# Layer with top-k cross-attention, state-space mixing, self-attention and routed experts

A Trainium2 kernel in raw Bass, and a series of changes to it. Each change is traced through the code, then its result is given.

Each engine runs its own program, and named semaphores order the engines, the DMAs and the reuse of one large SBUF buffer `AR` and of the eight banks of `PS`. After the attention and state-space stages, tokens are scattered to `xrows` by expert slot, loaded back as `XG`, transposed into `XET` (whose first `FIRST` columns come from one-hot products instead), and passed through 16 experts taken as `NPAIR` = 8 pairs. For a pair the tensor engine runs `pair_up` into banks 4 to 6 and `pair_down` into bank `m % 2` (64 full rows per expert) and bank 2 (16 tail rows per expert), while the scalar engine applies GELU and copies results into `Y` and `YT`. Pairs 0 to 6 are stored to `yrows` under `st_y0` and `st_y1` and gathered into `GA` by the gpsimd engine. The last pair stays on chip and is combined by one-hot products with `OWM` and `OWT`, counted by `last_ps`.

## The inputs

The reference program's inputs, by name, type and shape:

~~~text
x: float32 [4, 128, 512]
ctx_768: float32 [4, 2048, 384]
mask_BxS_bf1: bool [4, 128]
mask_BxS2_bf1: bool [4, 2048]
L0_xattn_Wq: float32 [512, 128]
L0_xattn_Wk: float32 [384, 128]
L0_xattn_Wv: float32 [384, 512]
L0_xattn_W_film_in: float32 [512, 1024]
L0_xattn_b_film_in: float32 [1024]
L0_xattn_W_film_out: float32 [512, 1024]
L0_xattn_b_film_out: float32 [1024]
L0_xattn_g_norm_in: float32 [512]
L0_xattn_b_norm_in: float32 [512]
L0_xattn_g_norm_out: float32 [512]
L0_xattn_b_norm_out: float32 [512]
L0_xattn_g_ffn: float32 [512]
L0_xattn_b_ffn: float32 [512]
L0_xattn_W1: float32 [512, 2048]
L0_xattn_b1: float32 [2048]
L0_xattn_W2: float32 [2048, 512]
L0_xattn_b2: float32 [512]
L0_xattn_log_dt: float32 [512]
L0_xattn_A_re: float32 [512, 64]
L0_xattn_A_im: float32 [512, 64]
L0_xattn_C_re: float32 [512, 64]
L0_xattn_C_im: float32 [512, 64]
L0_xattn_D_skip: float32 [512]
L0_xattn_mod_gate: float32 []
L0_attn_Wq: float32 [512, 512]
L0_attn_Wk: float32 [512, 512]
L0_attn_Wv: float32 [512, 512]
L0_attn_Wo: float32 [512, 512]
L0_ffn_gate_w: float32 [16, 512]
L0_ffn_w1: float32 [16, 512, 1024]
L0_ffn_w2: float32 [16, 1024, 512]
~~~

## The kernel

This version passes the check below. Parts that the changes do not touch are left out, as marked.

~~~python
import math
from contextlib import ExitStack
import numpy as np
import concourse.bass as bass
from concourse import mybir
P = 128
B, T, D = 4, 128, 512
G, DV = 2048, 384
XH, DH = 4, 32
TOPK = 32
NCH = 32
NST = 64
HID = 4 * D
NH = 16
E, F, CAP = 16, 1024, 80
KD = D // P
KV = DV // P
GC, GT = G // 512, G // P
NT = B * XH
LA, LB = 8, 16
SCALE = 1.0 / math.sqrt(DH)
EPS = 1e-5
MASKED = -1.0e30
TAKEN = -3.0e38
ROUND = float(1.5 * 2 ** 23)
TWO_PI = 6.283185
NSLOT = E * CAP
NROW = NSLOT + 2 * B * T
NXC = NSLOT // P
NPAIR, ROWS, TAIL = E // 2, 64, CAP - 64
FIRST = 2 * CAP + TAIL
XCH = [1] + [min((2 * CAP * (m + 1) + TAIL - 1) // P + 1, NXC) for m in range(1, NPAIR)] + [NXC]
GRP = [3 + 3 * m + XCH[m] - XCH[0] for m in range(NPAIR + 1)]
UP = [max(2 * m - 1, 0) for m in range(NPAIR)]
DOWN = [min(2 * m + 2, 2 * NPAIR - 1) for m in range(NPAIR)]
NPH, NSC = NT // 2, 5
VECS = ("b2", "g_out", "b_out")
PROJ = [("v", 0), ("v", 1), ("v", 2), ("q", 0), ("k", 0), ("v", 3)] + [(a, u) for u in range(1, 4) for a in "qk"]
PROJ_BANK = [6, 7, 6, 7, 6, 7, 6, 7, 6, 7, 6, 7]
CONST = {}
# ... lines 41 to 46 left out
NCONST = _at
NEAR = CONST["fxa"][0]
def shape_constants():
    c = np.zeros((P, NCONST), np.float32)
    def put(name, a):
        at, w = CONST[name]
        c[:, at:at + w] = a
# ... lines 54 to 85 left out
def sums_until(i):
    return 3 * (i // XH) + max(i % XH, 1)
def build(nc, I, out, xrows, yrows, kdram):
    fp32, bf16, u32, u8 = mybir.dt.float32, mybir.dt.bfloat16, mybir.dt.uint32, mybir.dt.uint8
    ALU, ACT, AX = mybir.AluOpType, mybir.ActivationFunctionType, mybir.AxisListType
    ctx = ExitStack()
    with ctx:
        def sb(name, shape, dt=fp32):
            return ctx.enter_context(nc.sbuf_tensor(name, shape, dt))
        class Sems(dict):
            def __missing__(self, name):
                self[name] = ctx.enter_context(nc.semaphore(name))
                return self[name]
        S_ = Sems()
        X = sb("X", [P, B, D])
        XT = sb("XT", [P, B, D])
        TT = sb("TT", [P, KD, D])
        QT = sb("QT", [P, B * T])
        CST = sb("CST", [P, NCONST])
        KA = sb("KA", [P, D])
        KP = sb("KP", [P, D])
        KB = sb("KB", [P, D])
        WQ = sb("WQ", [P, KD, P])
        WK = sb("WK", [P, KV, P])
        CCT = sb("CCT", [P, KV, B * T])
        CC = sb("CC", [P, DV])
        MU8 = sb("MU8", [P, G], u8)
        MROW = sb("MROW", [P, G], bf16)
        ONEB = sb("ONEB", [P, P], bf16)
        V32 = sb("V32", [P, 4, TOPK])
        FL = sb("FL", [P, 4])
        FQ = sb("FQ", [32, 4])
        SELB = sb("SELB", [P, B], bf16)
        FT = sb("FT", [32, 32])
        FTT = sb("FTT", [32, 32])
        FM = sb("FM", [1, 1], u32)
        EV = sb("EV", [P, TOPK])
        SM = sb("SM", [P, 4, 4])
        BN = sb("BN", [P, B, 6])
        MV = sb("MV", [P, B, 2])
        VE = sb("VE", [P, B])
        RS = sb("RS", [P, B])
        TM8 = sb("TM8", [P, B], u8)
        TM = sb("TM", [P, B])
        MG = sb("MG", [P, 1])
        DSK = sb("DSK", [P, KD])
        B1 = sb("B1", [P, HID // P])
        GFF = sb("GFF", [P, KD])
        BFF = sb("BFF", [P, KD])
# ... lines 135 to 138 left out
        PR = sb("PR", [P, B, E])
# ... lines 140 to 142 left out
        OH = sb("OH", [P, B, 2, E])
        PICK = sb("PICK", [P, B, E], bf16)
        TRIB = sb("TRIB", [P, P], bf16)
        RT = sb("RT", [P, B, E])
        RF = sb("RF", [P, B, E])
        R2 = sb("R2", [P, B, 2])
        SL = sb("SL", [P, B, 2])
        SLU = sb("SLU", [P, B, 2], u32)
        WT2 = sb("WT2", [P, B, 2])
        WS = sb("WS", [P, B, 4])
        EV3 = sb("EV3", [P, 1])
        GWT = sb("GWT", [P, KD, E])
        SCU = sb("SCU", [P, B, 2], u32)
        SC2 = sb("SC2", [P, B, 2])
        OKW = sb("OKW", [P, B, 2])
        LW = sb("LW", [P, B, 2])
        LS = sb("LS", [P, B, 2])
        IDB = sb("IDB", [P, P], bf16)
        CMB = sb("CMB", [P, P], bf16)
        WM = sb("WM", [P, 4, B])
        AR_W = 37888
        AR = sb("AR", [P, AR_W])
# ... lines 165 to 173 left out
        CTX = at(0, GT, DV)
        CXT = [at(6144, KV, 512), at(7680, KV, 512), at(0, KV, 512), at(1536, KV, 512)]
        KT = [at(9216, G), at(11264, G)]
        SC = [at(13312 + 2048 * n, G) for n in range(NSC)]
        W = [at(23552, G), X[:, :, :].rearrange("p b d -> p (b d)")]
        DS = TT[:, :, :].rearrange("p k d -> p (k d)")
        AT = at(25600, GT, P)
        XW = at(25600, G)
        ABC = at(25600, 4, D)
        SA = [at(31744 + 512 * n, D) for n in range(4)] + [CCT[:, n, :] for n in range(3)] \
            + [TT[:, n, :] for n in range(3)] + [at(31744 + 512 * n, D) for n in range(2)]
        ZT = at(27648, LB, P)
        MGN = at(29696, LB, P)
        PM = at(31744, P, LA)
        PW = at(32768, P, LA)
        AL, UT, A1, A2 = (at(33792 + 512 * n, D) for n in range(4))
        ZA = at(35840, P, LA)
        MA = at(36864, P, LA)
        KRAW = QT[:, :].rearrange("p (a b) -> p a b", b=P)
        KTD, DTE, RDEN = KA, KA, KP
        CAND = [KA[:, n * 256:(n + 1) * 256].rearrange("p (a b) -> p a b", b=8) for n in range(2)]
        RD = KP[:, :].rearrange("p (a b) -> p a b", b=LB)
        GRPS = P // 16
        GD = KB[:, :]
        WV = at(11264, KV, D)
        WFI = [at(6144 + 2 * D * k, 2 * D) for k in range(KD)]
        WFO = [at(o, 2 * D) for o in (19456, 20480, 13312, 14336)]
        G_IN, B_IN = at(10240, D), at(10752, D)
        BFI, BFO = at(29696, 2, D), at(30720, 2, D)
        CTT, XL = at(15360, KD, B * T), at(17408, B, D)
        U, US = [at(35840 + 512 * n, D) for n in range(4)], at(35328, D)
        GEL = at(0, HID // P, B * T)
        VEC = {n: at(11264 + 512 * k, D) for k, n in enumerate(VECS)}
        W1 = at(21504, KD, HID)
        W2 = at(29696, HID // P, D)
        WTR = at(21504, 4, KD, D)
        QA, KS, VA = at(29696, KD, B * T), at(31744, KD, B * T), at(33792, B, D)
        PB = at(35840, 4, B * T)
        PBT = at(13824, 4, B * T)
        ARC, AO = at(9728, B * T), at(19456, KD, B * T)
        ZRO = at(5632, D)
        XG = at(15872, NXC, D)
        XET = at(8192, KD, NSLOT + TAIL)
        EW = [at(0, 2, KD * F), at(29696, 2, KD * F), at(21504, 2, KD * F)]
        EW1 = [w.rearrange("p a (k n) -> p a k n", k=KD) for w in EW]
        EW2 = [w.rearrange("p a (k n) -> p a k n", k=F // P) for w in EW]
        GA = at(15872, B, 2, D)
        H, HTL = CCT[:, 0:2, :].rearrange("p a b -> p (a b)"), CCT[:, 2, :]
        HT = TT[:, 0:2, :].rearrange("p a (b c) -> p (a b) c", c=P)
        HTT = TT[:, 2, :].rearrange("p (a b) -> p a b", b=P)
        YT = [TT[:, 3, 0:256], TT[:, 3, 256:512]]
        Y = [XT[:, 0, :], XT[:, 1, :]]
        OWM, OWT = XT[:, 2, :], [XT[:, 3, :], KA[:, :]]
        OHF = at(13824, B, FIRST)
        OHM = KP[:, :].rearrange("p (a b) -> p a b", b=P)
        OHT = [v[:, :].rearrange("p (a b) -> p a b", b=P) for v in (KB, QT)]
        def c(name, rows=P):
            o, w = CONST[name]
            return CST[0:rows, o:o + w]
        ident = c("ident")
        PS = ctx.enter_context(nc.psum_tensor("PS", [P, 8, 512], fp32))
        block = ctx.enter_context(nc.Block())
        class Chain:
            def __init__(self, eng, name):
                self.eng, self.sem, self.n = eng, S_[name], 0
            def __call__(self, ins):
                self.n += 1
                ins.then_inc(self.sem, 1)
                self.eng.wait_ge(self.sem, self.n)
        @block.sync
        def _(eng):
            def load(dst, src, sem):
                eng.dma_start(dst, src).then_inc(S_[sem], 16)
            ctxv = I["ctx"].rearrange("b (j p) d -> b p j d", p=P)
            cxtv = I["ctxT"].rearrange("b (j p) g -> b p j g", p=P)
            def load_ctxT(n):
                b, k = divmod(n, GC)
                load(CXT[n if n < 4 else n % 2], cxtv[b, :, :, k * 512:k * 512 + 512],
                     f"ld_cxt{n if n < 4 else n % 2}")
            def load_ctx(b):
                for k in range(GC):
                    load(CTX[:, 4 * k:4 * k + 4, :], ctxv[b, :, 4 * k:4 * k + 4, :], f"ld_ctx{k}")
# ... lines 256 to 333 left out
            def load_half(s):
                for x in range(2):
                    if s in UP:
                        load(EW1[s % 3][:, x, :, :], w1v[2 * UP.index(s) + x], f"ld_e{s % 3}")
                    else:
                        load(EW2[s % 3][:, x, :, :], w2v[2 * DOWN.index(s) + x], f"ld_e{s % 3}")
# ... lines 340 to 348 left out
            for h in range(NXC // 2):
                lo = max(2 * h, 1)
                load(XG[:, lo:2 * h + 2, :], xgv[:, lo:2 * h + 2, :], f"ld_xg{h}")
            for s in range(3, 2 * NPAIR):
                if s - 3 in UP:
                    eng.wait_ge(S_["m1_ps"], UP.index(s - 3) + 1)
                else:
                    eng.wait_ge(S_["m2_ps"], DOWN.index(s - 3) + 1)
                load_half(s)
            for b in range(B):
# ... lines 359 to 362 left out
        def _(eng):
            link = Chain(eng, "pool_chain")
            def rstd(n, lo=0, hi=B):
                eng.wait_ge(S_["var"], n)
                eng.tensor_tensor(RS[:, lo:hi], VE[:, lo:hi], c("mhalf")[:, lo:hi], ALU.pow).then_inc(S_["rstd"], 1)
            def add_head(i):
# ... lines 369 to 372 left out
                if h == 1:
                    if b:
                        eng.wait_ge(S_["at_ps"], 4 * b)
                    else:
                        eng.wait_ge(S_["q_ps"], 2)
                    for half in (slice(0, G // 2), slice(G // 2, G)):
                        last = eng.tensor_tensor(DS[:, half], W[0][:, half], W[1][:, half], ALU.add)
                    last.then_inc(S_["added"], 1)
                else:
                    eng.wait_ge(S_["added"], sums_until(i) - 1)
                    for half in (slice(0, G // 2), slice(G // 2, G)):
                        last = eng.tensor_tensor(DS[:, half], DS[:, half], W[i % 2][:, half], ALU.add)
                    last.then_inc(S_["added"], 1)
            def fractions(q):
                eng.wait_ge(S_["whole"], q + 1)
                eng.tensor_tensor(ZA, ZA, MA, ALU.subtract).then_inc(S_["frac"], 1)
                for half in (slice(0, LB // 2), slice(LB // 2, LB)):
                    last = eng.tensor_tensor(ZT[:, half, :], ZT[:, half, :], MGN[:, half, :], ALU.subtract)
                last.then_inc(S_["frac"], 1)
# ... lines 392 to 401 left out
            def powers(q):
                eng.wait_ge(S_["swap"], 32 * (q + 1))
                a1, a2 = (v[:, q * P:(q + 1) * P].unsqueeze(2).broadcast_to([P, P, LA]) for v in (A1, A2))
                link(eng.tensor_tensor(PM, PM, a1, ALU.mult))
                link(eng.tensor_tensor(PW, PW, a2, ALU.mult))
                eng.tensor_tensor(PM, PM, PW, ALU.subtract).then_inc(S_["powers"], 1)
            def gains(b):
                eng.wait_ge(S_["xn"], b + 1)
                link(eng.tensor_tensor(XL[:, b, :], XL[:, b, :], G_IN, ALU.mult))
                eng.tensor_tensor(XL[:, b, :], XL[:, b, :], B_IN, ALU.add).then_inc(S_["xlg"], 1)
# ... lines 412 to 482 left out
                rstd(8 + 2 * b, b, b + 1)
                rstd(9 + 2 * b, b, b + 1)
            for b in range(B):
                rstd(16 + b, b, b + 1)
            eng.wait_ge(S_["st_zero"], 16)
            eng.wait_ge(S_["slots"], 1)
            for b in range(B):
                for k in range(2):
                    eng.indirect_dma_start(xrows, bass.IndirectOffsetOnAxis(ap=SCU[:, b, k:k + 1], axis=0),
                                           XL[:, b, :], None).then_inc(S_["st_x"], 16)
            eng.wait_ge(S_["gslots"], 1)
            eng.wait_ge(S_["xg_ps"], NXC - 1)
            eng.wait_ge(S_["st_y0"], 16 * 6 * (NPAIR // 2))
            eng.wait_ge(S_["st_y1"], 16 * 6 * (NPAIR // 2 - 1))
            for b in range(B):
                if b == B // 2:
                    eng.wait_ge(S_["m2_ps"], NPAIR)
                for k in range(2):
                    eng.indirect_dma_start(GA[:, b, k, :], None, yrows, bass.IndirectOffsetOnAxis(
                        ap=SLU[:, b, k:k + 1], axis=0)).then_inc(S_[f"ld_g{b}"], 16)
        @block.scalar
        def _(eng):
            link = Chain(eng, "act_chain")
            def columns(b, bank, ps, done):
                eng.wait_ge(S_[ps], b + 1)
                eng.activation(TT[:, :, b * T:(b + 1) * T], PS[:, bank, :].rearrange("p (a b) -> p a b", b=T),
                               ACT.Copy).then_inc(S_[done], 1)
            def context_keys(b, chunks):
                for k in chunks:
                    n = GC * b + k
                    eng.wait_ge(S_["kt_ps"], n + 1)
                    if k == 0 and b >= 2:
                        eng.wait_ge(S_["s_ps"], 2 * GC * (b - 1))
                    eng.activation(KT[b % 2][:, k * 512:(k + 1) * 512], PS[:, 4 + n % 2, :], ACT.Copy)\
                       .then_inc(S_["kt_sb"], 1)
            def scores(m, chunks):
                for k in chunks:
                    n = GC * m + k
                    eng.wait_ge(S_["s_ps"], n + 1)
                    for j in range(2):
                        i = 2 * m + j
                        if k == 0 and i >= NSC:
                            eng.wait_ge(S_["masked"], i - NSC + 1)
                        eng.activation(SC[i % NSC][:, k * 512:(k + 1) * 512], PS[:, 2 * (k % 2) + j, :], ACT.Copy)\
                           .then_inc(S_["s_sb"], 1)
            def exponentials(m):
                eng.wait_ge(S_["topk"], m + 1)
                pair = [(i, V32[:, i % 4, :], SM[:, i % 4, :]) for i in (2 * m, 2 * m + 1)]
                for i, v, a in pair:
                    link(eng.activation(a[:, 0:1], v[:, 0:1], ACT.Copy, scale=-SCALE))
                for i, v, a in pair:
                    link(eng.activation(EV[:, :], v, ACT.Exp, bias=a[:, 0:1], scale=SCALE, accum_out=a[:, 1:2]))
# ... lines 535 to 543 left out
            def attended_rows(b, part):
                for k in part:
                    eng.wait_ge(S_["at_ps"], 4 * b + k + 1)
                    if b and k == 0:
                        eng.wait_ge(S_["cc_ps"], b)
                    eng.activation(AT[:, 4 * k:4 * k + 4, :], PS[:, 5 + k % 2, :]
                                   .rearrange("p (a b) -> p a b", b=P), ACT.Copy).then_inc(S_["at_sb"], 1)
            def attended(b):
                eng.wait_ge(S_["cc_ps"], b + 1)
                eng.activation(CC[:, :], PS[:, 6, 0:DV], ACT.Copy, scale=TM[:, b:b + 1]).then_inc(S_["cc_sb"], 1)
                eng.wait_ge(S_["cct_ps"], b + 1)
                eng.activation(CCT[:, :, b * T:(b + 1) * T], PS[:, 6, 0:DV].rearrange("p (a b) -> p a b", b=P),
                               ACT.Copy).then_inc(S_["cct_sb"], 1)
            def lag_turns(q):
                ut = UT[:, q * P:(q + 1) * P]
                if q:
                    eng.wait_ge(S_["g_ps"], q)
                for k in range(LA):
                    eng.activation(ZA[:, :, k], ut, ACT.Identity, bias=c("off1"), scale=float(LB * k))
            def step_turns(q):
                ut = UT[:, q * P:(q + 1) * P]
                for k in range(LB):
                    last = eng.activation(ZT[:, k, :], ut, ACT.Identity, bias=c("off1"), scale=float(k))
                last.then_inc(S_["turn"], 1)
            def powers(q):
# ... lines 569 to 578 left out
                last.then_inc(S_["trig"], 1)
            def text_columns(b, bank):
                eng.wait_ge(S_["tr_ps"], b + 1)
                eng.activation(TT[:, :, b * T:(b + 1) * T], PS[:, bank, :].rearrange("p (a b) -> p a b", b=T),
                               ACT.Copy).then_inc(S_["tr_sb"], 1)
            eng.wait_ge(S_["ld_x"], 16)
            eng.dma_start(DTE[:, :], I["log_dt"].partition_broadcast(P)).then_inc(S_["ld_dt"], 16)
# ... lines 586 to 593 left out
            eng.wait_ge(S_["q_ps"], 1)
            eng.activation(QT[:, 0:T], PS[:, 6, 0:T], ACT.Copy).then_inc(S_["q_sb"], 1)
            eng.wait_ge(S_["ut"], 1)
            lag_turns(0)
# ... lines 598 to 608 left out
            for m in range(NPH + 1):
# ... lines 610 to 630 left out
                else:
# ... lines 632 to 638 left out
                    if m == 0:
                        for b in range(1, B):
                            text_columns(b, (5, 7)[b % 2])
                        eng.wait_ge(S_["q_ps"], 2)
                        eng.activation(QT[:, T:B * T], PS[:, 6, T:B * T], ACT.Copy).then_inc(S_["q_sb"], 1)
                    if m == 2:
                        eng.wait_ge(S_["ld_small"], 16 * 7)
                        link(eng.activation(TM[:, :], TM8[:, :], ACT.Copy))
                    if 2 <= q < 4:
                        attended(q - 2)
# ... lines 649 to 652 left out
            for k in range(KD):
                eng.wait_ge(S_["ct_ps"], k + 1)
                eng.activation(CTT[:, k, 0:3 * T], PS[:, k, 0:3 * T], ACT.Copy, scale=MG[:, 0:1])\
                   .then_inc(S_["ct_sb"], 1)
            eng.wait_ge(S_["ld_bf"], 32)
            for v in (BFI, BFO):
                eng.activation(v[:, 0, :], v[:, 0, :], ACT.Identity, bias=c("one"), scale=MG[:, 0:1])\
                   .then_inc(S_["gate"], 1)
                eng.activation(v[:, 1, :], v[:, 1, :], ACT.Copy, scale=MG[:, 0:1]).then_inc(S_["gate"], 1)
            attended_rows(3, range(4))
            attended(3)
            eng.wait_ge(S_["kt2_ps"], 1)
            eng.activation(KTD[:, :], PS[:, 5, :], ACT.Copy).then_inc(S_["ktd"], 1)
            eng.wait_ge(S_["ct_ps"], KD + 1)
            eng.activation(CTT[:, :, 3 * T:B * T], PS[:, 0, :].rearrange("p (a b) -> p a b", b=T),
                           ACT.Copy, scale=MG[:, 0:1]).then_inc(S_["ct_sb"], 1)
            eng.wait_ge(S_["spec_ps"], 1)
            for dst, bank in ((KA, 4), (KP, 5), (KB, 7)):
                eng.activation(dst[:, :], PS[:, bank, :], ACT.Copy).then_inc(S_["spec"], 1)
            def ffn_columns(b):
                eng.wait_ge(S_["th_ps"], b + 1)
                for k in range(KD):
                    last = eng.activation(TT[:, k, b * T:(b + 1) * T], PS[:, 5, k * P:(k + 1) * P], ACT.Identity,
                                          bias=BFF[:, k:k + 1], scale=GFF[:, k:k + 1])
                last.then_inc(S_["th_sb"], 1)
# ... lines 678 to 686 left out
            def projected(n):
                a, u = PROJ[n]
                dst = {"q": QA, "k": KS, "v": VA}[a]
                eng.wait_ge(S_["qkv_ps"], n + 1)
                eng.activation(dst[:, u, :], PS[:, PROJ_BANK[n], :], ACT.Copy).then_inc(S_["qkv_sb"], 1)
            def exponents(u):
                for j in range(4):
                    eng.wait_ge(S_["a_shift"], 4 * u + j + 1)
                    eng.activation(PB[:, j, :], PB[:, j, :], ACT.Exp, scale=SCALE).then_inc(S_["a_exp"], 1)
            def row_reciprocals(u):
                eng.wait_ge(S_["av_ps"], u + 1)
                if u:
                    eng.wait_ge(S_["ao_sb"], u)
                link(eng.activation(ARC, PS[:, 7, :], ACT.Ln))
                eng.activation(ARC, ARC, ACT.Exp, scale=-1.0).then_inc(S_["a_rec"], 1)
            def weights(u, part):
                for j in part:
                    eng.wait_ge(S_["pt_ps"], 4 * u + j + 1)
                    if u and j == 0:
                        eng.wait_ge(S_["av_ps"], u)
                    eng.activation(PBT[:, j, :], PS[:, 4 + j % 2, :], ACT.Copy).then_inc(S_["pt_sb"], 1)
            for n in range(3):
                projected(n)
# ... lines 710 to 735 left out
            for j in range(2):
                eng.wait_ge(S_["first_ps"], j + 1)
                eng.activation(XET[:, 2 * j:2 * j + 2, 0:FIRST], PS[:, j, 0:2 * FIRST]
                               .rearrange("p (a b) -> p a b", b=FIRST), ACT.Copy).then_inc(S_["first_sb"], 1)
            def pair_gelu(m):
                eng.wait_ge(S_["m1_ps"], m + 1)
                if m:
                    eng.wait_ge(S_["ht_ps"], 3 * m)
                eng.activation(H[:, 0:512], PS[:, 4, :], ACT.Gelu).then_inc(S_["h_sb"], 1)
                eng.activation(H[:, 512:1024], PS[:, 5, :], ACT.Gelu).then_inc(S_["h_sb"], 1)
                eng.activation(HTL, PS[:, 6, :], ACT.Gelu).then_inc(S_["h_sb"], 1)
            pair_gelu(0)
            for m in range(NPAIR):
                if m + 1 < NPAIR:
                    pair_gelu(m + 1)
                y, yt, st = Y[m % 2], YT[m % 2], f"st_y{m % 2}"
                eng.wait_ge(S_["mt_ps"], m + 1)
                if m >= 2:
                    eng.wait_ge(S_[st], 16 * 6 * (m // 2))
                eng.activation(yt, PS[:, 2, 0:256], ACT.Copy).then_inc(S_["y_sb"], 1)
                if m + 1 < NPAIR:
                    eng.wait_ge(S_["y_sb"], 2 * m + 1)
                    for x in range(2):
                        r = (2 * m + x) * CAP + ROWS
                        for n in range(2):
                            q = ROWS * x + 32 * n
                            eng.dma_start(yrows[r:r + TAIL, 256 * n:256 * n + 256], yt[q:q + TAIL, :])\
                               .then_inc(S_[st], 16)
                eng.wait_ge(S_["m2_ps"], m + 1)
                eng.activation(y, PS[:, m % 2, :], ACT.Copy).then_inc(S_["y_sb"], 1)
                if m + 1 < NPAIR:
                    eng.wait_ge(S_["y_sb"], 2 * m + 2)
                    for x in range(2):
                        r = (2 * m + x) * CAP
                        eng.dma_start(yrows[r:r + ROWS, :], y[ROWS * x:ROWS * x + ROWS, :]).then_inc(S_[st], 16)
        @block.vector
        def _(eng):
            link = Chain(eng, "dve_chain")
            exact_link = Chain(eng, "exact_chain")
            count = [0]
            def stats(src, b):
                count[0] += 1
                link(eng.bn_stats(out=BN[:, b, :], in_=src[:, b, :]))
                link(eng.bn_aggr(out=MV[:, b, :], in_=BN[:, b, :]))
                eng.tensor_scalar(VE[:, b:b + 1], MV[:, b, 1:2], EPS, None, ALU.add).then_inc(S_["var"], 1)
                return count[0]
            def normal(src, b, n, gain=None, bias=None, done=None):
                eng.wait_ge(S_["rstd"], n)
                last = eng.tensor_scalar(XL[:, b, :], src[:, b, :], MV[:, b, 0:1], RS[:, b:b + 1],
                                         ALU.subtract, ALU.mult)
                if gain is not None:
# ... lines 787 to 805 left out
            def chunk_maxima(i):
                s, per = SC[i % NSC], 512 * NCH // G
                for k in range(GC):
                    eng.wait_ge(S_["s_sb"], 2 * (GC * (i // 2) + k) + i % 2 + 1)
                    for n in range(per * k, per * (k + 1)):
                        last = eng.max(CAND[0][:, n, :], s[:, n * G // NCH:(n + 1) * G // NCH])
                link(last)
# ... lines 813 to 843 left out
            def masked(i):
                eng.wait_ge(S_["e_done"], i + 1)
                eng.scalar_tensor_tensor(out=W[i % 2], in0=SC[i % NSC], in1=W[i % 2],
                                         scalar=V32[:, i % 4, TOPK - 1:TOPK],
                                         op0=ALU.is_ge, op1=ALU.mult).then_inc(S_["masked"], 1)
            def whole(q):
                eng.wait_ge(S_["turn"], q + 1)
                link(eng.tensor_scalar(MA, ZA, ROUND, -ROUND, ALU.add, ALU.add))
                eng.tensor_scalar(MGN, ZT, ROUND, -ROUND, ALU.add, ALU.add).then_inc(S_["whole"], 1)
            def diagonal(q):
                eng.wait_ge(S_["g_ps"], q + 1)
                m = c("diag").unsqueeze(1).broadcast_to([P, P, 4])
                link(eng.tensor_tensor(GD.rearrange("p (a b) -> p a b", b=4),
                                       PS[:, 7, :].rearrange("p (a b) -> p a b", b=4), m, ALU.mult))
                eng.reduce_sum(RD[:, GRPS * q:GRPS * (q + 1), :],
                               GD.rearrange("p (a b c) -> p a b c", b=LB, c=4), AX.X).then_inc(S_["diag"], 1)
# ... lines 860 to 925 left out
            def last_powers():
                eng.wait_ge(S_["swap"], 32 * 4)
                a1, a2 = (v[:, 3 * P:4 * P].unsqueeze(2).broadcast_to([P, P, LA]) for v in (A1, A2))
                link(tt(PM, PM, a1, mul))
                link(tt(PW, PW, a2, mul))
                tt(PM, PM, PW, sub).then_inc(S_["powers"], 1)
# ... lines 932 to 995 left out
            for b in range(B):
# ... lines 997 to 999 left out
                if b >= 2:
                    r = slice(0, 3) if b == 2 else slice(3, B)
                    n = r.stop - r.start
                    link(eng.tensor_copy(I8F[:, r, :], I8[:, r, 0:2]))
# ... lines 1004 to 1009 left out
            link(eng.scalar_tensor_tensor(out=RT[:, :, :], in0=PS[:, 6, 0:B * E].rearrange("p (a b) -> p a b", b=E),
                                          scalar=1.0, in1=PICK[:, :, :], op0=add, op1=mul))
            for x, lo, w in ((0, 0, CAP), (1, CAP, CAP), (2, 2 * CAP, TAIL)):
                tt(OHF[:, :, lo:lo + w], c("slot")[:, 1:w + 1].unsqueeze(1).broadcast_to([P, B, w]),
                   RT[:, :, x:x + 1].broadcast_to([P, B, w]), ALU.is_equal).then_inc(S_["ohf"], 1)
            for k in range(2):
                link(tt(RF[:, :, :], RT[:, :, :], OH[:, :, k, :], mul))
                link(eng.reduce_sum(R2[:, :, k], RF[:, :, :], AX.X))
            link(ts(OKW[:, :, :], R2[:, :, :], float(CAP + 1), None, ALU.is_lt))
            spare = c("spare").rearrange("p (a b) -> p a b", b=2)
            link(eng.scalar_tensor_tensor(out=SL[:, :, :], in0=I8F[:, :, :], scalar=float(CAP), in1=R2[:, :, :],
                                          op0=mul, op1=add))
            link(eng.scalar_tensor_tensor(out=SC2[:, :, :], in0=SL[:, :, :], scalar=-1.0, in1=spare, op0=add, op1=sub))
            link(tt(SC2[:, :, :], SC2[:, :, :], OKW[:, :, :], mul))
            link(tt(SC2[:, :, :], SC2[:, :, :], spare, add))
            eng.tensor_copy(SCU[:, :, :], SC2[:, :, :]).then_inc(S_["slots"], 1)
            link(ts(SL[:, :, :], SL[:, :, :], -1.0, float(NSLOT - 2 * CAP - 1), add, ALU.min))
            eng.tensor_copy(SLU[:, :, :], SL[:, :, :]).then_inc(S_["gslots"], 1)
            link(tt(WS[:, :, 0], V8[:, :, 0], V8[:, :, 1], add))
# ... lines 1029 to 1048 left out
            def row_columns(n, g):
                lo = max(n * P, FIRST)
                eng.wait_ge(S_["xg_ps"], n)
                eng.tensor_copy(XET[:, :, lo:(n + 1) * P], PS[:, (3, 7)[g % 2], :]
                                .rearrange("p (a b) -> p a b", b=P)[:, :, lo - n * P:P]).then_inc(S_["tg_sb"], 1)
# ... lines 1054 to 1073 left out
        def _(eng):
            mm = eng.matmul
            def tr(dst, src, rows=P, **kw):
                return eng.transpose(dst, src, c("ident", rows)[:, 0:rows])
            def text_columns(b, bank):
                eng.wait_ge(S_["xt"], b + 1)
                for k in range(KD):
                    last = tr(PS[:, bank, k * P:(k + 1) * P], XT[:, b, k * P:(k + 1) * P])
                last.then_inc(S_["tr_ps"], 1)
            def queries(lo, hi):
                eng.wait_ge(S_["tr_sb"], hi)
                for k in range(KD):
                    last = mm(PS[:, 6, lo * T:hi * T], WQ[:, k, :], TT[:, k, lo * T:hi * T],
                              start=k == 0, stop=k == KD - 1)
                last.then_inc(S_["q_ps"], 1)
            def columns(b, bank, xl, done):
                eng.wait_ge(S_["xl"], xl + b + 1)
                for k in range(KD):
                    last = tr(PS[:, bank, k * P:(k + 1) * P], XL[:, b, k * P:(k + 1) * P])
                last.then_inc(S_[done], 1)
# ... lines 1094 to 1133 left out
            def context_rows(b):
                eng.wait_ge(S_["at_sb"], 4 * (b + 1))
                for g in range(GT):
                    if g % 4 == 0:
                        eng.wait_ge(S_[f"ld_ctx{g // 4}"], 16 * (b + 1))
                    last = mm(PS[:, 6, 0:DV], AT[:, g, :], CTX[:, g, :], start=g == 0, stop=g == GT - 1)
                last.then_inc(S_["cc_ps"], 1)
            def attended(b):
                eng.wait_ge(S_["cc_sb"], b + 1)
                for k in range(KV):
                    last = tr(PS[:, 6, k * P:(k + 1) * P], CC[:, k * P:(k + 1) * P])
                last.then_inc(S_["cct_ps"], 1)
# ... lines 1146 to 1169 left out
            for m in range(NPH + 1):
# ... lines 1171 to 1181 left out
                else:
# ... lines 1183 to 1196 left out
                    if 1 <= q < 4:
                        lags(q - 1)
            def film(b, w, bank, sem):
                for j in range(2):
                    for k in range(KD):
                        last = mm(PS[:, bank + j, :], CTT[:, k, b * T:(b + 1) * T], w[k][:, j * D:(j + 1) * D],
                                  start=k == 0, stop=k == KD - 1)
                last.then_inc(S_[sem], 1)
            def film_in(b):
                if b:
                    eng.wait_ge(S_["x2"], b)
                eng.wait_ge(S_["ct_sb"], KD if b < 1 else KD + 1)
                film(b, WFI, 0, "fi_ps")
            def film_out(b):
                eng.wait_ge(S_["x3"], b)
                film(b, WFO, 6, "fo_ps")
            def transform(b):
                eng.wait_ge(S_["x2"], b + 1)
                eng.wait_ge(S_["yf"], b)
                for n, m in enumerate(("fxa", "fxb")):
                    last = mm(PS[:, 2 + n, :], c(m), XL[:, b, :], start=True, stop=True)
                last.then_inc(S_["xf_ps"], 1)
            def inverse(b):
                eng.wait_ge(S_["yf"], b + 1)
                eng.wait_ge(S_["x3"], b)
                mm(PS[:, 4, :], c("ga"), U[0], start=True, stop=False)
                mm(PS[:, 4, :], c("gb"), U[2], start=False, stop=True).then_inc(S_["y_ps"], 1)
            eng.wait_ge(S_["ld_wv"], 16)
            eng.wait_ge(S_["cct_sb"], 3)
# ... lines 1226 to 1249 left out
            eng.wait_ge(S_["ktd"], 1)
            for m, bank in (("fxa", 4), ("fkp", 5), ("fkb", 7)):
                last = mm(PS[:, bank, :], c(m), KTD[:, :], start=True, stop=True)
            last.then_inc(S_["spec_ps"], 1)
            film_in(1)
# ... lines 1255 to 1267 left out
            def up(f, lo, hi):
                for k in range(KD):
                    last = mm(PS[:, f % 8, lo * T:hi * T], W1[:, k, f * P:(f + 1) * P], TT[:, k, lo * T:hi * T],
                              start=k == 0, stop=k == KD - 1)
                return last
# ... lines 1273 to 1316 left out
            def block_scores(u):
                eng.wait_ge(S_["qkv_sb"], 5 if u == 0 else 6 + 2 * u)
                for j in range(4):
                    if u:
                        eng.wait_ge(S_["a_shift"], 4 * u - 3 + j)
                    mm(PS[:, j, :].rearrange("p (a b) -> p a b", b=T), IDB[:, :],
                       CMB[:, :].unsqueeze(1).broadcast_to([P, B, T]), start=True, stop=False)
                for b in range(B):
                    t = slice(b * T, (b + 1) * T)
                    for j in range(4):
                        r = slice(DH * j, DH * j + DH)
                        last = mm(PS[:, j, t], QA[r, u, t], KS[r, u, t], start=False, stop=b == B - 1)
                        if b == B - 1:
                            last.then_inc(S_["as_ps"], 1)
# ... lines 1331 to 1339 left out
            def output(b, ks):
                t = slice(b * T, (b + 1) * T)
                if ks[0] == 0:
                    eng.wait_ge(S_["a_shift"], 13 + b)
# ... lines 1344 to 1347 left out
            def block_values(u):
# ... lines 1349 to 1352 left out
                for b in range(B):
                    t = slice(b * T, (b + 1) * T)
                    for j in range(4):
                        r, h = slice(DH * j, DH * j + DH), 4 * u + j
                        mm(PS[r, 6, t], VA[:, b, DH * h:DH * h + DH], PBT[:, j, t], start=True, stop=True)
                for j in range(4):
                    r = slice(DH * j, DH * j + DH)
                    last = mm(PS[r, 7, :], c("ones")[:, 0:DH], PBT[:, j, :], start=True, stop=True)
                last.then_inc(S_["av_ps"], 1)
            eng.wait_ge(S_["maskb"], 3)
# ... lines 1363 to 1390 left out
            def gate(b):
                eng.wait_ge(S_["tm_sb"], b + 1)
                for k in range(KD):
                    last = mm(PS[:, 6 + b // 3, b % 3 * E:(b % 3 + 1) * E], TT[:, k, b * T:(b + 1) * T], GWT[:, k, :],
                              start=k == 0, stop=k == KD - 1)
                return last
# ... lines 1397 to 1409 left out
            def row_columns(n, g):
                eng.wait_ge(S_[f"ld_xg{n // 2}"], 16)
                if g >= 2:
                    eng.wait_ge(S_["tg_sb"], g - 1)
                for k in range(KD):
                    last = tr(PS[:, (3, 7)[g % 2], k * P:(k + 1) * P], XG[:, n, k * P:(k + 1) * P])
                last.then_inc(S_["xg_ps"], 1)
            def pair_up(m):
                w, a, s = EW1[UP[m] % 3], 2 * m * CAP, UP[m]
                eng.wait_ge(S_[f"ld_e{s % 3}"], 32 * (s // 3 + 1))
                if m:
                    eng.wait_ge(S_["tg_sb"], GRP[m] - 3)
                    eng.wait_ge(S_["h_sb"], 3 * m)
                else:
                    eng.wait_ge(S_["first_sb"], 2)
                for j in range(2):
                    for k in range(KD):
                        for q in range(4):
                            x, at_ = q // 2, a + CAP * (q // 2) + 32 * (q % 2)
                            mm(PS[32 * q:32 * q + 32, 4 + j, :], XET[:, k, at_:at_ + 32],
                               w[:, x, k, 512 * j:512 * j + 512], start=k == 0, stop=k == KD - 1)
                for k in range(KD):
                    for q in range(4):
                        x, j, at_ = q // 2, q % 2, a + CAP * (q // 2) + ROWS
                        last = mm(PS[32 * q:32 * q + 32, 6, :], XET[:, k, at_:at_ + 32],
                                  w[:, x, k, 512 * j:512 * j + 512], start=k == 0, stop=k == KD - 1)
                last.then_inc(S_["m1_ps"], 1)
            def pair_down(m):
                w, s = EW2[DOWN[m] % 3], DOWN[m]
                eng.wait_ge(S_[f"ld_e{s % 3}"], 32 * (s // 3 + 1))
                eng.wait_ge(S_["tg_sb"], GRP[m + 1])
                if m:
                    eng.wait_ge(S_["y_sb"], 2 * m)
                for f in range(F // P):
                    for q in range(4):
                        x, n = q // 2, q % 2
                        at_ = ROWS * x + 32 * (f // 4)
                        last = mm(PS[32 * q:32 * q + 32, 2, 0:256], HTT[:, f % 4, at_:at_ + 32],
                                  w[:, x, f, 256 * n:256 * n + 256], start=f == 0, stop=f == F // P - 1)
                last.then_inc(S_["mt_ps"], 1)
                for f in range(F // P):
                    for q in range(4):
                        last = mm(PS[32 * q:32 * q + 32, m % 2, :], HT[:, f, 32 * q:32 * q + 32], w[:, q // 2, f, :],
                                  start=f == 0, stop=f == F // P - 1)
                last.then_inc(S_["m2_ps"], 1)
            eng.wait_ge(S_["ohf"], 3)
            for j in range(2):
                for x in range(2):
                    k = 2 * j + x
                    for b in range(B):
                        last = mm(PS[:, j, x * FIRST:(x + 1) * FIRST], XL[:, b, k * P:(k + 1) * P], OHF[:, b, :],
                                  start=b == 0, stop=b == B - 1)
                last.then_inc(S_["first_ps"], 1)
            pair_up(0)
            eng.wait_ge(S_["ohl"], 1)
            for n, src in enumerate((OHM, OHT[0], OHT[1])):
                if n == 2:
                    eng.wait_ge(S_["tg_sb"], 1)
                for b in range(B):
                    last = tr(PS[:, (3, 7)[n % 2], b * P:(b + 1) * P], src[:, b, :])
                last.then_inc(S_["ow_ps"], 1)
            for m in range(NPAIR):
                for n in range(XCH[m], XCH[m + 1]):
                    row_columns(n, GRP[m] + n - XCH[m])
                eng.wait_ge(S_["h_sb"], 3 * (m + 1))
                for j in range(3):
                    g = GRP[m + 1] - 3 + j
                    eng.wait_ge(S_["tg_sb"], g - 1)
                    for f in range(4):
                        src = H[:, (4 * j + f) * P:(4 * j + f + 1) * P] if j < 2 else HTL[:, f * P:(f + 1) * P]
                        last = tr(PS[:, (3, 7)[g % 2], f * P:(f + 1) * P], src)
                    last.then_inc(S_["ht_ps"], 1)
                if m + 1 < NPAIR:
                    pair_up(m + 1)
                pair_down(m)
            bank = (4, 5, 3, 7)
            eng.wait_ge(S_["y_sb"], 2 * NPAIR - 1)
            for b in range(B):
                for n in range(2):
                    mm(PS[:, bank[b], 256 * n:256 * n + 256], OWT[n][:, b * T:(b + 1) * T], YT[(NPAIR - 1) % 2],
                       start=n == 0, stop=False)
            eng.wait_ge(S_["y_sb"], 2 * NPAIR)
            for b in range(B):
                mm(PS[:, bank[b], :], OWM[:, b * T:(b + 1) * T], Y[(NPAIR - 1) % 2], start=False, stop=True)\
                    .then_inc(S_["last_ps"], 1)
_ARGS = {"x": "x", "ctx": "ctx_768", "ctxT": "ctx_768", "mask_x": "mask_BxS_bf1", "mask_ctx": "mask_BxS2_bf1",
         "Wq": "L0_xattn_Wq", "Wk": "L0_xattn_Wk", "Wv": "L0_xattn_Wv", "W_film_in": "L0_xattn_W_film_in",
         "b_film_in": "L0_xattn_b_film_in", "W_film_out": "L0_xattn_W_film_out",
         "b_film_out": "L0_xattn_b_film_out", "g_in": "L0_xattn_g_norm_in", "b_in": "L0_xattn_b_norm_in",
         "g_out": "L0_xattn_g_norm_out", "b_out": "L0_xattn_b_norm_out", "g_ffn": "L0_xattn_g_ffn",
         "b_ffn": "L0_xattn_b_ffn", "W1": "L0_xattn_W1", "b1": "L0_xattn_b1", "W2": "L0_xattn_W2",
         "b2": "L0_xattn_b2", "log_dt": "L0_xattn_log_dt", "A_re": "L0_xattn_A_re", "A_im": "L0_xattn_A_im",
         "C_re": "L0_xattn_C_re", "C_im": "L0_xattn_C_im", "D_skip": "L0_xattn_D_skip",
         "mod_gate": "L0_xattn_mod_gate", "Aq": "L0_attn_Wq", "Ak": "L0_attn_Wk", "Av": "L0_attn_Wv",
         "Ao": "L0_attn_Wo", "gate_w": "L0_ffn_gate_w", "w1": "L0_ffn_w1", "w2": "L0_ffn_w2"}
def kernel(**inputs):
    import numpy as _np
    import concourse.bacc as _bacc
    from concourse import mybir as _mybir
    from concourse.bass_utils import run_bass_kernel_spmd as _run
    nc = _bacc.Bacc("TRN2", target_bir_lowering=False, num_devices=1)
    arrays, aps = {}, {}
    for name, arg in _ARGS.items():
# ... lines 1513 to 1525 left out
        aps[name] = nc.dram_tensor(f"in_{name}", a.shape, _mybir.dt.from_np(a.dtype), kind="ExternalInput").ap()
    arrays["in_consts"] = shape_constants()
    aps["consts"] = nc.dram_tensor("in_consts", (P, NCONST), _mybir.dt.float32, kind="ExternalInput").ap()
    out = nc.dram_tensor("out", (B, T, D), _mybir.dt.float32, kind="ExternalOutput").ap()
    xrows = nc.dram_tensor("token_rows", (NROW, D), _mybir.dt.float32, kind="Internal").ap()
    yrows = nc.dram_tensor("expert_rows", (NSLOT - 2 * CAP, D), _mybir.dt.float32, kind="Internal").ap()
    kdram = nc.dram_tensor("s4d_kernel", (D, LA * LB), _mybir.dt.float32, kind="Internal").ap()
    build(nc, aps, out, xrows, yrows, kdram)
    r = _run(nc, [arrays], core_ids=[0])
    return r.results[0]["out"]
~~~

## The check

Each version is built for the chip and then run in the instruction-level simulator with its race detector on. The run must end, and the outputs must be finite and agree with the reference within bounds. A version can fail by a data race (a PSUM bank conflict among them), a semaphore race, a deadlock, NaN or inf, wrong values, a read of memory that it has not written, or a refusal by the build. The simulator fills memory that was never written with NaN and refuses most reads of bytes that still belong to an earlier tile.

## Change 1, to the kernel above

~~~diff
--- before.py
+++ after.py
@@ -1482,15 +1482,12 @@
                 if m + 1 < NPAIR:
                     pair_up(m + 1)
                 pair_down(m)
-            bank = (4, 5, 3, 7)
-            eng.wait_ge(S_["y_sb"], 2 * NPAIR - 1)
-            for b in range(B):
-                for n in range(2):
-                    mm(PS[:, bank[b], 256 * n:256 * n + 256], OWT[n][:, b * T:(b + 1) * T], YT[(NPAIR - 1) % 2],
-                       start=n == 0, stop=False)
             eng.wait_ge(S_["y_sb"], 2 * NPAIR)
             for b in range(B):
-                mm(PS[:, bank[b], :], OWM[:, b * T:(b + 1) * T], Y[(NPAIR - 1) % 2], start=False, stop=True)\
+                t, bank = slice(b * T, (b + 1) * T), (4, 5, 3, 7)[b]
+                mm(PS[:, bank, :], OWM[:, t], Y[(NPAIR - 1) % 2], start=True, stop=False)
+                mm(PS[:, bank, 0:256], OWT[0][:, t], YT[(NPAIR - 1) % 2], start=False, stop=False)
+                mm(PS[:, bank, 256:512], OWT[1][:, t], YT[(NPAIR - 1) % 2], start=False, stop=True)\
                     .then_inc(S_["last_ps"], 1)
 _ARGS = {"x": "x", "ctx": "ctx_768", "ctxT": "ctx_768", "mask_x": "mask_BxS_bf1", "mask_ctx": "mask_BxS2_bf1",
          "Wq": "L0_xattn_Wq", "Wk": "L0_xattn_Wk", "Wv": "L0_xattn_Wv", "W_film_in": "L0_xattn_W_film_in",
~~~

The final combine on the tensor engine now waits once for the last `y_sb` count, starts each of the four banks with the `OWM` product, and then adds the two `OWT` halves. Two things are to be checked: whether columns 0:256 and 256:512 of each bank hold complete sums when `last_ps` rises, and whether banks 4, 5, 3 and 7 have no pending reader when `OWM` starts them.

The scalar engine raises `y_sb` twice per pair, so 16 covers the last copies into both `YT[1]` and `Y[1]`. For each `b` the `OWM` product writes all 512 columns of its bank with `start=True`, which clears the bank's written-bits and sets them again on every column. `OWT[0]` then adds to columns 0:256 and `OWT[1]` to 256:512, both with `start=False`. The Trainium skill, "TensorE: Matmul & The Clock Gate", states that matmuls complete in program order. `last_ps` sits on the third product, so both halves are complete when it rises.

Banks 4 and 5 were last read by `pair_gelu(7)`, whose activations bring `h_sb` to 24. The loop waits for `3 * (m + 1)`, which is 24 at `m` = 7, before its transposes.

Banks 3 and 7 carry the numbered groups up to `GRP[8] - 1` = 35, with one `tg_sb` count per group. `pair_down(7)` waits for `GRP[m + 1]` = 36. None of the four banks has a pending reader when `OWM` starts it.

Verdict: it passes the check.

Result: the version passed the check.

## Change 2, on top of change 1

~~~diff
--- before.py
+++ after.py
@@ -749,25 +749,20 @@
                 if m + 1 < NPAIR:
                     pair_gelu(m + 1)
                 y, yt, st = Y[m % 2], YT[m % 2], f"st_y{m % 2}"
-                eng.wait_ge(S_["mt_ps"], m + 1)
+                eng.wait_ge(S_["m2_ps"], m + 1)
                 if m >= 2:
                     eng.wait_ge(S_[st], 16 * 6 * (m // 2))
+                eng.activation(y, PS[:, m % 2, :], ACT.Copy).then_inc(S_["y_sb"], 1)
                 eng.activation(yt, PS[:, 2, 0:256], ACT.Copy).then_inc(S_["y_sb"], 1)
                 if m + 1 < NPAIR:
-                    eng.wait_ge(S_["y_sb"], 2 * m + 1)
-                    for x in range(2):
-                        r = (2 * m + x) * CAP + ROWS
-                        for n in range(2):
-                            q = ROWS * x + 32 * n
-                            eng.dma_start(yrows[r:r + TAIL, 256 * n:256 * n + 256], yt[q:q + TAIL, :])\
-                               .then_inc(S_[st], 16)
-                eng.wait_ge(S_["m2_ps"], m + 1)
-                eng.activation(y, PS[:, m % 2, :], ACT.Copy).then_inc(S_["y_sb"], 1)
-                if m + 1 < NPAIR:
-                    eng.wait_ge(S_["y_sb"], 2 * m + 2)
+                    eng.wait_ge(S_["y_sb"], 2 * (m + 1))
                     for x in range(2):
                         r = (2 * m + x) * CAP
                         eng.dma_start(yrows[r:r + ROWS, :], y[ROWS * x:ROWS * x + ROWS, :]).then_inc(S_[st], 16)
+                        for n in range(2):
+                            q = ROWS * x + 32 * n
+                            eng.dma_start(yrows[r + ROWS:r + CAP, 256 * n:256 * n + 256], yt[q:q + TAIL, :])\
+                               .then_inc(S_[st], 16)
         @block.vector
         def _(eng):
             link = Chain(eng, "dve_chain")
@@ -1442,15 +1437,14 @@
                     eng.wait_ge(S_["y_sb"], 2 * m)
                 for f in range(F // P):
                     for q in range(4):
+                        mm(PS[32 * q:32 * q + 32, m % 2, :], HT[:, f, 32 * q:32 * q + 32], w[:, q // 2, f, :],
+                           start=f == 0, stop=f == F // P - 1)
+                for f in range(F // P):
+                    for q in range(4):
                         x, n = q // 2, q % 2
                         at_ = ROWS * x + 32 * (f // 4)
                         last = mm(PS[32 * q:32 * q + 32, 2, 0:256], HTT[:, f % 4, at_:at_ + 32],
                                   w[:, x, f, 256 * n:256 * n + 256], start=f == 0, stop=f == F // P - 1)
-                last.then_inc(S_["mt_ps"], 1)
-                for f in range(F // P):
-                    for q in range(4):
-                        last = mm(PS[32 * q:32 * q + 32, m % 2, :], HT[:, f, 32 * q:32 * q + 32], w[:, q // 2, f, :],
-                                  start=f == 0, stop=f == F // P - 1)
                 last.then_inc(S_["m2_ps"], 1)
             eng.wait_ge(S_["ohf"], 3)
             for j in range(2):
~~~

The change runs the full-row down products before the tail products, drops `mt_ps`, and copies and stores `y` and `yt` together after `m2_ps`. Two things are to be checked: whether `m2_ps` and `y_sb` still order the reads and rewrites of banks `m % 2` and 2, and whether stores per pair still add up to the `st_y0` and `st_y1` counts awaited.

`pair_down(m)` first waits for `y_sb >= 2 * m`, and the scalar engine adds two counts per pair. By then pair `m - 1` has been copied out of bank 2 and pair `m - 2` out of bank `m % 2`, so both may be rewritten. `m2_ps` is raised on the last tail product, and matmuls complete in program order, so the full-row products issued earlier are finished too. The scalar engine's `m2_ps >= m + 1` therefore guards both copies. The final combine in the version it starts from waits only for `2 * NPAIR`, so exchanging the two counts inside a pair upsets no wait there.

After `y_sb >= 2 * (m + 1)` each `x` issues one store of `y` and two of `yt`: 6 per pair, or 96 counts. Rows `r + ROWS` to `r + CAP` are the same 16 tail rows. At `m` = 2 the 96 awaited on `st_y0` is all that pair 0 adds. The gpsimd engine awaits 384 for pairs 0, 2, 4, 6 and 288 for pairs 1, 3, 5, again the full totals.

Verdict: it passes the check.

Result: the version passed the check.

## Change 3, to the kernel above

~~~diff
--- before.py
+++ after.py
@@ -495,8 +495,6 @@
             eng.wait_ge(S_["st_y0"], 16 * 6 * (NPAIR // 2))
             eng.wait_ge(S_["st_y1"], 16 * 6 * (NPAIR // 2 - 1))
             for b in range(B):
-                if b == B // 2:
-                    eng.wait_ge(S_["m2_ps"], NPAIR)
                 for k in range(2):
                     eng.indirect_dma_start(GA[:, b, k, :], None, yrows, bass.IndirectOffsetOnAxis(
                         ap=SLU[:, b, k:k + 1], axis=0)).then_inc(S_[f"ld_g{b}"], 16)
@@ -1484,10 +1482,11 @@
                 pair_down(m)
             bank = (4, 5, 3, 7)
             eng.wait_ge(S_["y_sb"], 2 * NPAIR - 1)
-            for b in range(B):
-                for n in range(2):
-                    mm(PS[:, bank[b], 256 * n:256 * n + 256], OWT[n][:, b * T:(b + 1) * T], YT[(NPAIR - 1) % 2],
-                       start=n == 0, stop=False)
+            for s in range(B):
+                for q in range(4):
+                    b, n, r = (q + s) % B, q % 2, slice(32 * q, 32 * q + 32)
+                    mm(PS[:, bank[b], 256 * n:256 * n + 256], OWT[n][r, b * T:(b + 1) * T],
+                       YT[(NPAIR - 1) % 2][r, :], start=s == 0, stop=False)
             eng.wait_ge(S_["y_sb"], 2 * NPAIR)
             for b in range(B):
                 mm(PS[:, bank[b], :], OWM[:, b * T:(b + 1) * T], Y[(NPAIR - 1) % 2], start=False, stop=True)\
~~~

The change removes the `m2_ps` wait among the `GA` gathers and splits the final `OWT` products into 32-row pieces rotated over the four banks. Two things are to be checked: whether the remaining waits cover everything the gathers read from `yrows` and overwrite in `GA`, and whether each bank receives every needed `OWT` piece, with `start` clearing it only before its first.

`yrows` has `NSLOT - 2 * CAP` = 1120 rows, those of pairs 0 to 6. Six stores a pair give 384 on `st_y0` and 288 on `st_y1`, both awaited in full, so every row is written. `GA` covers words 15872 to 19967 of `AR`, inside `XG`, and `xg_ps >= 9` follows the transposes that read chunks 1 to 9. The expert weights nearest above begin at 21504. The gathers are covered.

For a fixed `b`, `(q + s) % B` picks each `q` once, so every bank gets four pieces, and `start` is set only on its first, at `s` = 0. But `r` places the operands in row tile `q`. At `s` = 0, `q` = 1 writes bank 5, columns 256:512, from rows 32:64. Three matmuls later `s` = 1, `q` = 0 writes bank 5, columns 0:256, from rows 0:32.

Both outputs span 128 partitions. The Trainium skill, "PSUM — Partial Sum Buffer", says different row tiles may not access one bank at once and software must order them. No wait stands between these two, so they collide in bank 5.

Verdict: it fails with a data race.

Result: the version failed with a data race.

~~~text
PsumBankConflict: PSUM bank conflict (core 0): PE WRITE(PS) and the earlier PE WRITE(PS) both use PSUM bank 5, partitions 0-31, and nothing orders them: the earlier instruction is PE instruction #2135 and engine PE is only synchronized with PE instructions through #2101. PSUM collision: two Tensor Engine matmuls from different row tiles (stationary operands at SBUF partitions 32 and 0, tiling mode 32x128) write the same PSUM bank quadrant (partitions 0-127 and 0-127) without ordering. The PE array runs different row tiles of one tiling mode concurrently; on trn2 this is NRT error 1004 (PSUM_COLLISION) at 4 or more fp32 columns per matmul and silently wrong sums at 1-2 columns. Order the two with a semaphore wait, or put them on different banks. (neuron-cc's scheduler fences such pairs, in a pass concourse does not run; Tile serializes the accesses to each PSUM bank.)
[cut]
~~~

## Change 4, on top of change 2

~~~diff
--- before.py
+++ after.py
@@ -495,8 +495,6 @@
             eng.wait_ge(S_["st_y0"], 16 * 6 * (NPAIR // 2))
             eng.wait_ge(S_["st_y1"], 16 * 6 * (NPAIR // 2 - 1))
             for b in range(B):
-                if b == B // 2:
-                    eng.wait_ge(S_["m2_ps"], NPAIR)
                 for k in range(2):
                     eng.indirect_dma_start(GA[:, b, k, :], None, yrows, bass.IndirectOffsetOnAxis(
                         ap=SLU[:, b, k:k + 1], axis=0)).then_inc(S_[f"ld_g{b}"], 16)
@@ -1445,6 +1443,11 @@
                         at_ = ROWS * x + 32 * (f // 4)
                         last = mm(PS[32 * q:32 * q + 32, 2, 0:256], HTT[:, f % 4, at_:at_ + 32],
                                   w[:, x, f, 256 * n:256 * n + 256], start=f == 0, stop=f == F // P - 1)
+                last.then_inc(S_["mt_ps"], 1)
+                for f in range(F // P):
+                    for q in range(4):
+                        last = mm(PS[32 * q:32 * q + 32, m % 2, :], HT[:, f, 32 * q:32 * q + 32], w[:, q // 2, f, :],
+                                  start=f == 0, stop=f == F // P - 1)
                 last.then_inc(S_["m2_ps"], 1)
             eng.wait_ge(S_["ohf"], 3)
             for j in range(2):
~~~

The change removes the `m2_ps` wait among the `GA` gathers, and `pair_down` now increments `mt_ps` after the tail products and issues the full-row products a second time. Two things are to be checked: whether the second pass into bank `m % 2` leaves each product counted once, and whether the remaining waits protect the bytes of `GA` and `yrows` that the gathers touch.

`F // P` is 8, and both passes over bank `m % 2` set `start=f == 0` for each `q`. Each product takes 32 columns of `HT`, so it writes one 32-partition quadrant. In the second pass the `f` = 0 product clears that quadrant's written-bits and overwrites the earlier sum, and `f` = 1 to 7 add to it. Each product is counted once. The scalar engine copies bank `m % 2` only after `m2_ps >= m + 1`, raised on the last product of the second pass, and the reload of the `EW2` slot also waits on `m2_ps`. Its loop in the version it starts from has no wait on `mt_ps`, so that increment holds up nothing in it.

The gathers still wait for `st_y0` at 384 and `st_y1` at 288: six stores of 16 for four pairs and for three. That is every store into the 1120 rows of `yrows`, and `SLU` is capped at row 1119. `GA` occupies words 15872 to 19967, within `XG`. `xg_ps >= 9` covers the transposes that read chunks 1 to 9, and the weights in `EW` lie below 8192 or from 21504 up.

Verdict: it passes the check.

Result: the version passed the check.

## Change 5, on top of change 2

~~~diff
--- before.py
+++ after.py
@@ -759,10 +759,6 @@
                     for x in range(2):
                         r = (2 * m + x) * CAP
                         eng.dma_start(yrows[r:r + ROWS, :], y[ROWS * x:ROWS * x + ROWS, :]).then_inc(S_[st], 16)
-                        for n in range(2):
-                            q = ROWS * x + 32 * n
-                            eng.dma_start(yrows[r + ROWS:r + CAP, 256 * n:256 * n + 256], yt[q:q + TAIL, :])\
-                               .then_inc(S_[st], 16)
         @block.vector
         def _(eng):
             link = Chain(eng, "dve_chain")
@@ -1437,14 +1433,15 @@
                     eng.wait_ge(S_["y_sb"], 2 * m)
                 for f in range(F // P):
                     for q in range(4):
-                        mm(PS[32 * q:32 * q + 32, m % 2, :], HT[:, f, 32 * q:32 * q + 32], w[:, q // 2, f, :],
-                           start=f == 0, stop=f == F // P - 1)
-                for f in range(F // P):
-                    for q in range(4):
                         x, n = q // 2, q % 2
                         at_ = ROWS * x + 32 * (f // 4)
                         last = mm(PS[32 * q:32 * q + 32, 2, 0:256], HTT[:, f % 4, at_:at_ + 32],
                                   w[:, x, f, 256 * n:256 * n + 256], start=f == 0, stop=f == F // P - 1)
+                last.then_inc(S_["mt_ps"], 1)
+                for f in range(F // P):
+                    for q in range(4):
+                        last = mm(PS[32 * q:32 * q + 32, m % 2, :], HT[:, f, 32 * q:32 * q + 32], w[:, q // 2, f, :],
+                                  start=f == 0, stop=f == F // P - 1)
                 last.then_inc(S_["m2_ps"], 1)
             eng.wait_ge(S_["ohf"], 3)
             for j in range(2):
~~~

The change removes the stores of `yt` into `yrows`, and `pair_down` again runs the tail products first, incrementing `mt_ps` between them and the full-row products. Two things are to be checked: whether `st_y0` and `st_y1` reach the counts awaited by the scalar and gpsimd engines, and whether every `yrows` row that the gathers can name has been written.

Without the stores of `yt`, a pair issues two stores, adding 32 to its semaphore. At `m` = 2 the scalar engine runs `pair_gelu(3)`, passes `m2_ps >= 3`, and waits for `16 * 6 * (m // 2)` = 96 on `st_y0`. Pair 0 alone has stored under that name, so it holds 32. Further stores under that name come only after this wait, in this same loop, so the scalar engine stops with `y_sb` at 4.

`pair_down(2)` needed only 4 and leaves `m2_ps` at 3. The tensor engine goes on through pair 3's transposes, with `h_sb` at 12, and `pair_up(4)`, then stands in `pair_down(3)` at `y_sb >= 6`. The sync engine parks before half 11, whose slot held half 8, `DOWN[3]`, and needs `m2_ps >= 4`. `xg_ps` stops at 6, and the gpsimd engine waits for 9. Nothing can move.

The second place is broken too: rows 64 to 79 of each expert's 80 in `yrows` are no longer written, so a gather naming one would read unwritten memory. The gpsimd engine is parked before its gathers, so the stall comes first.

Verdict: it deadlocks.

Result: the version deadlocked.

~~~text
DeadlockException: Deadlock detected!
simulate(): machine quiescent with 54 timeline(s) still parked — deadlock:
  core 0 I-1372: parked on SemWait { wait: SyncWait { sync_type: semaphore, id: 183, ant_name: Some("st_y0"), wait_mode: sem_ge_imm, wait_value: Some(96), wait_reg: None }, receive_overhead_ns: 8 }
  core 0 I-1373: parked on DeviceAcquire { device: Engine { engine: Activation, component: WAIT_STAGE }, role: OTHER, parts: DeviceParts { mask: 65535, mode: 0 } }
  core 0 I-1375: parked on DeviceAcquire { device: Engine { engine: Activation, component: WAIT_STAGE }, role: OTHER, parts: DeviceParts { mask: 65535, mode: 0 } }
  core 0 I-199: parked on SemWait { wait: SyncWait { sync_type: semaphore, id: 156, ant_name: Some("m2_ps"), wait_mode: sem_ge_imm, wait_value: Some(4), wait_reg: None }, receive_overhead_ns: 0 }
[cut]
~~~
